# A change to a kernel

A Trainium2 kernel in raw Bass. Each change is traced through the code before it is run; then its result is given, and at the end why.

## The inputs

From the reference program:

~~~python
kernel_name = 'mk_vit_tower_d2_tok_img768_r4_1c9512'
~~~

The reference program's inputs, by name, type and shape:

~~~text
x: float32 [16, 3, 96, 96]
L0_tok_W_proj: float32 [192, 768]
L0_tok_b_proj: float32 [192]
L0_attn_gamma: float32 [192]
L0_attn_beta: float32 [192]
L0_attn_w_qkv: float32 [192, 2304]
L0_attn_w_out: float32 [768, 192]
L0_attn_b_out: float32 [192]
L0_ffn_w_in: float32 [1024, 192]
L0_ffn_g_in: float32 [192]
L0_ffn_w_out: float32 [192, 512]
L0_ffn_g_out: float32 [512]
L1_attn_qkv_weight: float32 [576, 192]
L1_attn_q_bias: float32 [192]
L1_attn_v_bias: float32 [192]
L1_attn_proj_weight: float32 [192, 192]
L1_attn_proj_bias: float32 [192]
L1_attn_ttt_lr_weight: float32 [12, 1, 192]
L1_attn_ttt_lr_bias: float32 [12, 1]
L1_attn_ttt_norm_weight: float32 [12, 16]
L1_attn_ttt_norm_bias: float32 [12, 16]
L1_attn_W1: float32 [12, 16, 16]
L1_attn_b1: float32 [12, 1, 16]
L1_ffn_gate_w: float32 [8, 192]
L1_ffn_w13: float32 [8, 1024, 192]
L1_ffn_w2: float32 [8, 192, 512]
L1_ffn_norm_w: float32 [8, 192]
~~~

## The kernel

This version passes the check below. Parts that the changes do not touch are left out, as marked.

~~~python
import math
from contextlib import ExitStack
import numpy as np
import concourse.bass as bass
from concourse import mybir
F32, F16, U32 = mybir.dt.float32, mybir.dt.float16, mybir.dt.uint32
ALU, ACT, AX = mybir.AluOpType, mybir.ActivationFunctionType, mybir.AxisListType
B, NP, D = 16, 36, 192
T = B * NP
CPP = 768
KC = CPP // 128
NT = -(-T // 128)
HF = D // 2
AH, AD = 12, 64
HP = AH // 2
PAIRS = B // 2
FH = 512
TH, TD = 12, 16
G3 = 3
TT = -(-B // G3)
TR = G3 * NP
E, CAP = 8, int(math.ceil(1.25 * 2 * T / 8))
# ... lines 23 to 26 left out
QCOLS = ((0, T // 2 + 64 - NP), (T // 2 + 64 - NP, T))
PARTS = ((0, 0), (0, 1), (1, 0))
MAGIC = 12582912.0
TABLES = ("tri", "iota", "iota8", "slot", "rowbase", "spare", "early", "tid", "bmask", "hsel", "bd")
# ... lines 31 to 37 left out
def rows_of(i):
    return min(128, T - 128 * i)
def tower(nc, d, out):
    ctx = ExitStack()
    with ctx:
        def sb(name, shape, dt=F32):
            return ctx.enter_context(nc.sbuf_tensor(name, shape, dt))
        def sem(name):
            return ctx.enter_context(nc.semaphore(name))
# ... lines 47 to 96 left out
        sg = carve(at, 4, FH)
# ... lines 98 to 151 left out
        xc = sb("xc", [128, NT, D])
# ... lines 153 to 155 left out
        def row(name, r=128):
            o, n = ROWS[name]
            return rows[0:r, o:o + n]
# ... lines 159 to 168 left out
        bmask = sb("bmask", [TR, G3])
        hsel = sb("hsel", [HF, 2, TH])
        bd = sb("bd", [HF + 1, HF])
        stage_a, stage2 = sb("stage_a", [128, 4 * FH]), sb("stage2", [128, 4, D])
        stage13 = stage_a[0:HF, :].rearrange("p (j n) -> p j n", j=2)
        woraw = arenaK[:, K_W:K_W + HP * D].rearrange("p (k n) -> p k n", k=HP)
        wiq, w2q = sb("wiq", [HF, 2, 2 * FH], F16), sb("w2q", [128, 4, D], F16)
        wa = sb("wa", [HF, 2, 2 * D])
        wb = sb("wb", [HF, 2, 2 * D + TH])
        wkn = sb("wkn", [HF, 2, D])
        w1s = sb("w1s", [HF, 2, TD])
        bdw1 = sb("bdw1", [HF + 1, 2, HF])
        wpj = sb("wpj", [HF, 2, D])
        gateT = sb("gateT", [HF, 2, E])
        st, mv = sb("st", [128, NT, 6]), sb("mv", [128, NT, 2])
        arg, rs, half_ = sb("arg", [128, 2 * NT]), sb("rs", [128, 2 * NT]), sb("mhalf", [128, 2 * NT])
        mx, sm, ri = sb("mx", [128, 2, AH]), sb("sm", [128, 2, AH]), sb("ri", [128, 2, AH])
        am, c1, qs = sb("am", [128, NT]), sb("c1", [128, NT]), sb("qs", [128, NT])
        am2, c2, ssq = sb("am2", [128, NT]), sb("c2", [128, NT]), sb("ssq", [128, NT])
        wsum, mw, sw, mwd = sb("wsum", [128, 2]), sb("mw", [128, 2]), sb("sw", [128, 2]), sb("mwd", [128, 2])
        tail = 4 * (EW13 + EW2)
        hv = [arenaV[0:TR, tail + TT * TH * n:tail + TT * TH * (n + 1)] for n in range(6)]
        sig = arenaV[0:TR, tail + TT * TH * 6:tail + TT * TH * 7].rearrange("p (t h) -> p t h", t=TT)
        rowb = rows[0:TR, 0:2 * D + TH]
        gam2, b1c = row("b_out", TR), row("b1", TR)
        wmean = sb("wmean", [HF, 2])
# ... lines 195 to 201 stand in the diff
        dve_s, act_s, pool_s = sem("dve_step"), sem("act_step"), sem("pool_step")
        ln_arg, ln_pow, ln_x = sem("ln_arg"), sem("ln_pow"), sem("ln_x")
        ld = {}
        def loaded(name):
            name = "tables" if name in TABLES else name
            if name not in ld:
                ld[name] = sem(f"loaded_{name}")
            return ld[name]
# ... lines 210 to 217 stand in the diff
        negated = sem("expert_hi_negated")
        x_hi, x_lo, wv_hi, wv_lo, wqk_hi, wqk_lo, wo_hi, wo_lo = (sem(n) for n in (
            "patch_hi", "patch_lo", "wv_hi", "wv_lo", "wqk_hi", "wqk_lo", "wo_hi", "wo_lo"))
        xn_hi, xn_lo, q_hi, k_hi, v_hi, p_hi, p_lo, ao_hi = (sem(n) for n in (
            "xn_hi", "xn_lo", "q_hi", "k_hi", "v_hi", "p_hi", "p_lo", "ao_hi"))
        tt_sq, tt_var, tt_sqrt, tt_sig, tt_g = (sem(n) for n in (
            "ttt_square", "ttt_var", "ttt_sqrt", "ttt_sigmoid", "ttt_grad"))
        tw_hi, tw_lo, x1_hi = (sem(n) for n in ("ttt_weight_hi", "ttt_weight_lo", "ttt_x_hi"))
        z_squared, e_done, o_done = (sem(n) for n in ("ttt_z_squared", "ttt_rstd_spread", "ttt_out"))
        mk_done, lam, ex1, cw_done, xs_f, xs_hi, xs_done = (sem(n) for n in (
            "mask_done", "logit_gap", "gap_exp", "cw_done", "xs_scaled", "xs_hi", "xs_lo"))
        oh_done, oht_done, z_hi, act_hi, act_lo, yp_done = (sem(n) for n in (
            "onehot", "onehotT", "z_hi", "act_hi", "act_lo", "y_split"))
        cleared, placed, x_stored, picked, tok_done, get_done = (sem(n) for n in (
            "scratch_cleared", "zero_made", "x_rows_stored", "choices_onehot", "tokens_marked", "get_index"))
        gathered = [sem(f"rows_of_choice{x}_gathered") for x in range(2)]
        zr_loaded = [sem(f"rows_of_expert{e}_loaded") for e in range(E)]
        y_stored = [sem(f"y_of_expert{e}_stored") for e in range(E)]
        fin, stored = sem("output_ready"), sem("output_stored")
        use, count = {}, [0] * 8
        ring = [0, list(range(8))]
        def plan(*key, at=None):
            if at is None:
                at = ring[1][ring[0] % len(ring[1])]
                ring[0] += 1
            use[key] = (at, count[at])
            count[at] += 1
# ... lines 245 to 256 left out
        for s in range(PAIRS + 4):
            if 0 <= s - 4:
                plan("PV", s - 4)
            if 0 <= s - 3 < PAIRS:
                plan("PT", s - 3, 0)
                plan("PT", s - 3, 1)
            if s < 3:
                for hp in (2 * s, 2 * s + 1):
                    plan("k", hp, 1)
# ... lines 266 to 273 stand in the diff
        idle_from = count[IDLE]
        ring = [0, [b for b in range(8) if b != IDLE]]
        FFN_ORDER = [("xiT", 0), ("xiT", 1), ("xiT", 2), ("gate", 0), ("gate", 1), ("xiT", 3), ("xiT", 4)] + [
# ... lines 277 to 351 left out
        class Steps:
            def __init__(self, eng, s):
                self.eng, self.s, self.n = eng, s, 0
            def do(self, ins):
                ins.then_inc(self.s, 1)
                self.n += 1
            def settle(self):
                if self.n:
                    self.eng.wait_ge(self.s, self.n)
            def then(self, ins):
                self.do(ins)
                self.settle()
        def expert_high(pool, e):
            if e == 0:
                wait_full(pool, "PV", PAIRS - 1)
            if e == E - 1:
                wait_full(pool, "proj", NT - 1)
            nc.gpsimd.dma_start(w13p[e][:, 0], d["w13"][:, e]).then_inc(expert_loaded[e], 16)
            nc.gpsimd.dma_start(w2p[e][:, 0], d["w2"][:, e]).then_inc(expert_loaded[e], 16)
        def negate_high(act, e):
            act.wait_ge(expert_loaded[e], 32)
            nc.scalar.activation(w13p[e][:, 1], w13p[e][:, 0], ACT.Copy, scale=-1.0).then_inc(negated, 1)
            nc.scalar.activation(w2p[e][:, 1], w2p[e][:, 0], ACT.Copy, scale=-1.0).then_inc(negated, 1)
        def expert_low(pool, e):
            pool.wait_ge(negated, 2 * e + 2)
            nc.gpsimd.dma_start(w13p[e][:, 1], d["w13"][:, e], accum_op=ALU.add).then_inc(expert_loaded[e], 16)
            nc.gpsimd.dma_start(w2p[e][:, 1], d["w2"][:, e], accum_op=ALU.add).then_inc(expert_loaded[e], 16)
        block = ctx.enter_context(nc.Block())
        @block.sync
        def _(sp):
            def load(dst, name, src=None):
                sp.dma_start(dst, d[name] if src is None else src).then_inc(loaded(name), 16)
            for k in range(KC):
                sp.dma_start(xraw[:, k, :], d["xT"][:, k, :]).then_inc(loaded(f"x{k}"), 16)
                sp.dma_start(wpraw[:, k, :], d["wpT"][:, k, :]).then_inc(loaded(f"x{k}"), 16)
# ... lines 387 to 433 left out
        def _(pe):
# ... lines 435 to 446 left out
            pe.wait_ge(loaded("idh"), 16)
            def x_transposed(key, ln, tiles=range(NT)):
                pe.wait_ge(loaded("idf"), 16)
# ... lines 450 to 485 left out
            def output_projection(i):
                pe.wait_ge(wo_lo, 1)
                r = rows_of(i)
                wait_evac(pe, "PV", min(PAIRS - 1, (128 * (i + 1) - 1) // 72))
                bk = claim(pe, "wo", i)
                for hp in range(HP):
                    for n, (a_, w_) in enumerate(PARTS):
                        ins = mm(bk[0:r, 0:D], aoT[:, a_, hp, 128 * i:128 * i + r], woT[:, w_, hp, :],
                                 start=hp + n == 0, stop=hp == HP - 1 and n == 2)
                fills(ins, "wo", i)
# ... lines 496 to 520 left out
            for s in range(PAIRS + 4):
# ... lines 522 to 524 left out
                if 0 <= p < PAIRS:
# ... lines 526 to 530 left out
                        fills(ins, "PT", p, c)
                if s < 3:
                    for hp in (2 * s, 2 * s + 1):
# ... lines 534 to 541 stand in the diff
                for _ in range(n):
                    mm(bank[IDLE][:, :], idh[:, :], tri[:, 0:1].broadcast_to([128, 512]), start=True, stop=True)
            pe.wait_ge(free[IDLE], idle_from)
            pe.wait_ge(loaded("tri"), 16)
            keep_awake(20)
            def xi_transposed(i):
                r = rows_of(i)
                bk = claim(pe, "xiT", i)
                pe.wait_ge(q_ready, i + 1)
# ... lines 551 to 554 left out
            def gate_up(i):
                r = rows_of(i)
                pe.wait_ge(wq_done, 2)
                wait_evac(pe, "xiT", i)
                for key, o in (("gate", FH), ("up", 0)):
                    bk = claim(pe, key, i)
                    for j in range(2):
                        ins = mm(bk[0:r, :], xiT[:, j, 128 * i:128 * i + r], wiq[:, j, o:o + FH], start=j == 0, stop=j == 1)
                    fills(ins, key, i)
            for key, i in FFN_ORDER:
                (xi_transposed if key == "xiT" else gate_up)(i)
# ... lines 566 to 572 stand in the diff
                    ins = mm(bk[0:HF, D * c + HF * j:D * c + HF * j + HF], wkn[:, j, HF * c:HF * c + HF], bdw1[0:HF, j, :],
                             start=True, stop=True)
            fills(ins, "wz")
            for i in range(NT):
# ... lines 577 to 580 left out
                pe.wait_ge(yi_done, i + 1)
# ... lines 582 to 599 left out
            def ttt_linear(grp):
                for key, w, o, n in (("B", wb16, 0, 2 * D + TH), ("A", wa16, D, D)):
# ... lines 602 to 618 left out
            pe.wait_ge(loaded("tables"), 16 * len(TABLES))
            pe.wait_ge(zeroed, 4)
            def weight_gradient(t):
                pe.wait_ge(tt_g, t // 3 + 1)
                wait_evac(pe, "A", t)
                for j in range(2):
                    bk = claim(pe, "gW", t, j)
                    for b in range(G3):
                        ins = mm(bk[0:HF + 1, HF * b:HF * b + HF], Km[:, G3 * t + b, j, :], GG[:, t, HF * j:HF * j + HF],
                                 start=True, stop=True)
# ... lines 629 to 635 stand in the diff
                for j in range(2):
                    wait_evac(pe, "gW", u, j)
                bk = claim(pe, "Z", u)
                for j in range(2):
                    mm(bk[0:HF, TR * j:TR * j + TR], bdw1[:, j, :], q32[:, j, TR * u:TR * u + TR], start=True, stop=False)
# ... lines 641 to 646 left out
            for n in range(2):
# ... lines 648 to 655 left out
                for t in range(3):
                    pe.wait_ge(z_squared, 3 * n + t + 1)
                    for j in range(2):
                        ins = mm(bk[0:TR, TH * t:TH * t + TH], sqf[:, t, j, :], hsel[:, j, :], start=j == 0, stop=j == 1)
# ... lines 660 to 669 left out
            pe.wait_ge(loaded("wpj"), 16)
# ... lines 671 to 686 left out
            pe.wait_ge(loaded("gateT"), 16)
# ... lines 688 to 697 left out
            pe.wait_ge(loaded("tables"), 16 * len(TABLES))
# ... lines 699 to 816 left out
        def _(dve):
            st_ = Steps(dve, dve_s)
            v = nc.vector
            def stats(i, A, c, second=None):
# ... lines 821 to 825 left out
                v.tensor_scalar(arg[0:r, i:i + 1], mv[0:r, i, 1:2], A, c, ALU.mult, ALU.add).then_inc(ln_arg, 1)
            def normalise(n, i, last=True):
                r = rows_of(i)
                dve.wait_ge(ln_pow, n)
                ins = v.tensor_scalar(xc[0:r, i, :], h[0:r, i, :], mv[0:r, i, 0:1], rs[0:r, i:i + 1], ALU.subtract, ALU.mult)
                if last:
                    ins.then_inc(ln_x, 1)
                return ins
            for k in range(KC):
                dve.wait_ge(x_hi, 2 * k + 2)
                v.tensor_tensor(xpT[:, 1, k, :], xraw[:, k, :], xpT[:, 0, k, :], ALU.subtract).then_inc(x_lo, 1)
                v.tensor_tensor(wp16[:, 1, k, :], wpraw[:, k, :], wp16[:, 0, k, :], ALU.subtract).then_inc(x_lo, 1)
            dve.wait_ge(loaded("rows"), 16)
# ... lines 839 to 848 left out
            v.tensor_tensor(wqkv[:, 1, :, 1536:], wqkvraw[:, :, 1536:], wqkv[:, 0, :, 1536:], ALU.subtract).then_inc(wv_lo, 1)
            for i in range(NT):
                r = rows_of(i)
                dve.wait_ge(xn_hi, i + 1)
                v.tensor_tensor(x16[:, 1, :, 128 * i:128 * i + r], xnT[:, :, 128 * i:128 * i + r],
                                x16[:, 0, :, 128 * i:128 * i + r], ALU.subtract).then_inc(xn_lo, 1)
            for n in range(2):
                dve.wait_ge(wqk_hi, n + 1)
                o = slice(768 - 768 * n, 1536 - 768 * n)
                v.tensor_tensor(wqkv[:, 1, :, o], wqkvraw[:, :, o], wqkv[:, 0, :, o], ALU.subtract).then_inc(wqk_lo, 1)
            dve.wait_ge(loaded("w_in"), 16)
            dve.wait_ge(loaded("w_out2"), 16)
            v.tensor_reduce(wsum[0:HF, 0:1], stage13[:, :, :], AX.XY, ALU.add, apply_absolute_value=True).then_inc(wq_part, 1)
            v.tensor_reduce(wsum[:, 1:2], stage2[:, :, :], AX.XY, ALU.add, apply_absolute_value=True).then_inc(wq_part, 1)
            for i in range(NT):
                r = rows_of(i)
                for c in range(2):
                    bk = wait_full(dve, "v", i, c)
                    dve.wait_ge(v_hi, 2 * i + c + 1)
                    frees(v.tensor_tensor(v_sb[0:r, i, 6 * c:6 * c + 6, :, 1], bk[0:r, 0:384].rearrange("p (h c) -> p h c", h=6),
                                          v_sb[0:r, i, 6 * c:6 * c + 6, :, 0], ALU.subtract), "v", i, c)
# ... lines 870 to 872 left out
            st_.settle()
            wait_evac(dve, "wmean")
            st_.do(v.reciprocal(sw[:], mw[:]))
            st_.then(v.tensor_scalar(mwd[:], mw[:], 1.0 / 127.0, None, ALU.mult))
            def kq_low(hp, n):
                bk = wait_full(dve, "k", hp, n)
                dve.wait_ge(k_hi, HP * n + hp + 1)
                for x in range(2):
                    o = slice(64 * x, 64 * x + 64)
                    ins = v.tensor_tensor(Kbd[o, 1, hp, 8 * n:8 * n + 8, NP * x:NP * x + NP],
                                          bk[o, 0:288].rearrange("p (b k) -> p b k", k=NP),
                                          Kbd[o, 0, hp, 8 * n:8 * n + 8, NP * x:NP * x + NP], ALU.subtract)
# ... lines 885 to 887 left out
                o = slice(*QCOLS[n])
                frees(v.scalar_tensor_tensor(out=qT[:, 1, hp, o], in0=bk[:, 0:o.stop - o.start], scalar=AD ** -0.5,
                                             in1=qT[:, 0, hp, o], op0=ALU.mult, op1=ALU.subtract), "q", hp, n)
# ... lines 891 to 921 stand in the diff
                r = rows_of(i)
                bk = wait_full(dve, "wo", i)
                frees(v.tensor_tensor(h[0:r, i, :], bk[0:r, 0:D], h[0:r, i, :], ALU.add), "wo", i)
                wait_evac(dve, "wo", i)
                stats(i, 1.0 + 1e-6, 1e-11)
            dve.wait_ge(hbias, 1)
            for s in range(PAIRS + 4):
                p = s - 1
                if 0 <= p < PAIRS:
                    dve.wait_ge(exped, p + 1)
                    st_.then(v.tensor_reduce(sm[:, p % 2, :], P[:, p % 3, :].rearrange("p (h k) -> p h k", k=NP), AX.X, ALU.add))
                    if p >= 2:
                        dve.wait_ge(normed, p - 1)
                    v.reciprocal(ri[:, p % 2, :], sm[:, p % 2, :]).then_inc(rinved, 1)
                if s < PAIRS:
                    bk = wait_full(dve, "S", s)
                    sv = bk[:, 0:432].rearrange("p (h k) -> p h k", k=NP)
                    st_.then(v.tensor_reduce(mx[:, s % 2, :], sv, AX.X, ALU.max))
                    if s >= 3:
                        dve.wait_ge(p_lo, s - 2)
                    frees(v.tensor_tensor(P[:, s % 3, :].rearrange("p (h k) -> p h k", k=NP), sv,
                                          mx[:, s % 2, :].unsqueeze(2).broadcast_to([128, AH, NP]), ALU.subtract), "S", s)
                p = s - 2
                if 0 <= p < PAIRS:
# ... lines 946 to 948 left out
                    v.tensor_tensor(P16[:, p % 2, 1, :], P[:, p % 3, :], P16[:, p % 2, 0, :], ALU.subtract).then_inc(p_lo, 1)
# ... lines 950 to 953 left out
                if 0 <= p:
# ... lines 955 to 957 left out
                    frees(v.tensor_tensor(aoT[:, 1, :, o], bk[:, 0:432].rearrange("p (h q) -> p h q", h=HP), aoT[:, 0, :, o],
                                          ALU.subtract), "PV", p)
                if s == 3:
                    st_.then(v.tensor_scalar(stage2[:], stage2[:], sw[:, 1:2], 1.0, ALU.mult, ALU.min))
                    v.tensor_scalar(stage2[:], stage2[:], -1.0, MAGIC, ALU.max, ALU.add).then_inc(wq_sum, 1)
                if s == 4:
                    st_.then(v.tensor_scalar(stage13[:], stage13[:], sw[0:HF, 0:1], 1.0, ALU.mult, ALU.min))
                if s == 5:
                    v.tensor_scalar(stage13[:], stage13[:], -1.0, MAGIC, ALU.max, ALU.add).then_inc(wq_sum, 1)
# ... lines 967 to 1002 stand in the diff
                    bk = wait_full(dve, "up", i)
                    wait_evac(dve, "gate", i)
                    if i >= 3:
                        dve.wait_ge(sq_done, i - 2)
                        dve.wait_ge(yg_done, i - 2)
                    frees(v.scalar_tensor_tensor(out=y[0:r, i % 3, :], in0=bk[0:r, :], scalar=c1[0:r, i:i + 1],
                                                 in1=sg[0:r, i % 4, :], op0=ALU.mult, op1=ALU.mult), "up", i)
                if 0 <= s - 2 < NT:
                    i, r = s - 2, rows_of(s - 2)
                    dve.wait_ge(pow2, i + 1)
# ... lines 1013 to 1022 stand in the diff
                    v.tensor_scalar(arg[0:r, NT + i:NT + i + 1], ssq[0:r, i:i + 1], 1.0 / FH, 1e-6, ALU.mult, ALU.add).then_inc(arg2, 1)
                    dve.wait_ge(yg_done, i + 1)
                    st_.do(v.tensor_reduce(am2[0:r, i:i + 1], sg[0:r, i % 4, :], AX.X, ALU.max, apply_absolute_value=True))
                if s == 3:
                    bk = wait_full(dve, "wz")
                    frees(v.tensor_copy(wb[:, :, D:2 * D], bk[0:HF, 0:2 * D].rearrange("p (c n) -> p c n", c=2)), "wz")
                if s == 7:
                    dve.wait_ge(tw_hi, 2)
                    v.tensor_tensor(wb16[:, 1], wb[:, :, :], wb16[:, 0], ALU.subtract).then_inc(tw_lo, 1)
                if 0 <= s - 4:
# ... lines 1033 to 1038 left out
                    if i >= 1:
                        normalise(2 * NT + i, i - 1)
            normalise(3 * NT, NT - 1)
            for i in range(NT):
# ... lines 1043 to 1045 left out
                frees(v.tensor_tensor(xnp[:, 1, :, 128 * i:128 * i + r], bk[0:HF, 0:256].rearrange("p (j n) -> p j n", j=2)[:, :, 0:r],
                                      xnp[:, 0, :, 128 * i:128 * i + r], ALU.subtract), "x1T", i)
            NH3 = 3 * TH
            def heads(ap, n):
                return ap[:, n * NH3:(n + 1) * NH3]
            def flat(x, n):
                return x[:, 3 * n:3 * n + 3, :].rearrange("p t (h c) -> p (t h) c", c=TD)
            def bc(ap):
                return ap.unsqueeze(2).broadcast_to([TR, NH3, TD])
# ... lines 1055 to 1058 left out
            def key_variance(n):
# ... lines 1060 to 1062 left out
                v.tensor_scalar(a, a, 1.0 / TD, 1e-6, ALU.mult, ALU.add).then_inc(tt_var, 1)
# ... lines 1064 to 1080 left out
            def gradient(n):
# ... lines 1082 to 1092 left out
                st_.do(v.tensor_reduce(heads(hv[3], n), gg, AX.X, ALU.add))
                st_.settle()
                st_.then(v.tensor_reduce(heads(hv[4], n), sq, AX.X, ALU.add))
                st_.do(v.tensor_scalar(heads(hv[4], n), heads(hv[4], n), 1.0 / TD, None, ALU.mult))
                st_.do(v.tensor_scalar(heads(hv[3], n), heads(hv[3], n), 1.0 / TD, None, ALU.mult))
                st_.settle()
                dve.wait_ge(tt_sig, n + 1)
                st_.do(v.scalar_tensor_tensor(out=heads(hv[5], n), in0=r_, scalar=-1.0 / (TD * NP),
                                              in1=sig[:, 3 * n:3 * n + 3, :].rearrange("p t h -> p (t h)"), op0=ALU.mult, op1=ALU.mult))
                st_.then(v.tensor_tensor(sq, xh, bc(heads(hv[4], n)), ALU.mult))
                st_.then(v.tensor_tensor(gg, gg, sq, ALU.subtract))
                st_.then(v.tensor_tensor(gg, gg, bc(heads(hv[3], n)), ALU.subtract))
                v.tensor_tensor(gg, gg, bc(heads(hv[5], n)), ALU.mult).then_inc(tt_g, 1)
            def state_variance(n):
                bk = wait_full(dve, "var", n)
                frees(v.tensor_scalar(heads(hv[0], n), bk[0:TR, 0:NH3], 1.0 / TD, 1e-6, ALU.mult, ALU.add), "var", n)
            def rstd_spread(n):
                head_rstd(n, 2 + n + 1)
                rb = heads(hv[1], n).rearrange("p (t h) -> p t h", h=TH).unsqueeze(3).broadcast_to([TR, 3, TH, TD])
                v.tensor_copy(E32[:, 3 * n:3 * n + 3, :].rearrange("p t (h c) -> p t h c", c=TD), rb).then_inc(e_done, 1)
            def output(n):
# ... lines 1114 to 1120 left out
                for j in range(2):
                    c = slice(3 * TR * n, 3 * TR * (n + 1))
                    wait_evac(dve, "R", n, j)
                    ins = v.scalar_tensor_tensor(out=xnT[:, j, c].rearrange("p (t n) -> p t n", t=3),
                                                 in0=q32[0:HF, j, c].rearrange("p (t n) -> p t n", t=3),
                                                 scalar=cols[:, 6 + j:7 + j], in1=zT[:, g_, j, :], op0=ALU.add, op1=ALU.add)
# ... lines 1127 to 1132 stand in the diff
            linear(1)
            key_variance(1)
            for t in range(3):
# ... lines 1136 to 1145 left out
            st_.settle()
            dve.wait_ge(hbias, 2)
            for i in range(NT):
# ... lines 1149 to 1153 left out
                if i >= 1:
                    normalise(3 * NT + i, i - 1)
            normalise(4 * NT, NT - 1)
            for i in range(NT):
                r = rows_of(i)
                v.tensor_scalar(xs[0:r, i, :], h[0:r, i, :], mv[0:r, i, 0:1], rs[0:r, NT + i:NT + i + 1],
                                ALU.subtract, ALU.mult).then_inc(xs_f, 1)
# ... lines 1161 to 1164 left out
            st_.settle()
# ... lines 1166 to 1171 left out
            v.tensor_tensor(wts[:, :, 0], top[:, :, 1], top[:, :, 0], ALU.subtract).then_inc(lam, 1)
            st_.settle()
            st_.then(v.tensor_copy(topf[:], topi[:]))
            dve.wait_ge(loaded("tables"), 16 * len(TABLES))
# ... lines 1176 to 1181 left out
            def x_low(tiles):
                for i in tiles:
                    r = rows_of(i)
                    dve.wait_ge(xs_hi, i + 1)
                    v.tensor_tensor(xsp[0:r, 1, i, :], xs[0:r, i, :], xsp[0:r, 0, i, :], ALU.subtract).then_inc(xs_done, 1)
# ... lines 1187 to 1195 left out
            dve.wait_ge(loaded("tables"), 16 * len(TABLES))
# ... lines 1197 to 1230 left out
            def activated_low(e):
# ... lines 1232 to 1234 left out
                v.tensor_tensor(actp2[e % 2][:, 1], actf[:, :, :], actp2[e % 2][:, 0], ALU.subtract).then_inc(act_lo, 1)
            def routing_weights():
# ... lines 1237 to 1248 left out
                v.tensor_tensor(cwp[:, :, :, 1], cw[:], cwp[:, :, :, 0], ALU.subtract).then_inc(cw_done, 1)
# ... lines 1250 to 1273 left out
            def y_weighed(e):
# ... lines 1275 to 1285 left out
                v.tensor_tensor(yp2[n][:, 1], yf[:, :, :], yp2[n][:, 0], ALU.subtract).then_inc(yp_done, 1)
# ... lines 1287 to 1337 left out
        def _(act):
# ... lines 1339 to 1343 left out
            for k in range(KC):
                act.wait_ge(loaded(f"x{k}"), 32)
                a(xpT[:, 0, k, :], xraw[:, k, :], ACT.Copy).then_inc(x_hi, 1)
                a(wp16[:, 0, k, :], wpraw[:, k, :], ACT.Copy).then_inc(x_hi, 1)
            act.wait_ge(loaded("cols"), 16)
            act.wait_ge(loaded("wv"), 16)
            a(wqkv[:, 0, :, 1536:], wqkvraw[:, :, 1536:], ACT.Copy).then_inc(wv_hi, 1)
            act.wait_ge(loaded("wk"), 16)
            a(wqkv[:, 0, :, 768:1536], wqkvraw[:, :, 768:1536], ACT.Copy).then_inc(wqk_hi, 1)
            for i in range(NT):
                r = rows_of(i)
                bk = wait_full(act, "xnT", i)
                for j in range(2):
                    ins = a(xnT[:, j, 128 * i:128 * i + r], bk[0:HF, 128 * j:128 * j + r], ACT.Identity,
                            scale=cols[:, j:j + 1], bias=cols[:, 2 + j:3 + j])
# ... lines 1359 to 1361 left out
            act.wait_ge(loaded("wq"), 16)
# ... lines 1363 to 1369 left out
            def kq_high(hp, n):
# ... lines 1371 to 1377 left out
                c0, c1 = QCOLS[n]
                a(qT[:, 0, hp, c0:c1], bk[:, 0:c1 - c0], ACT.Copy, scale=AD ** -0.5).then_inc(q_hi, 1)
# ... lines 1380 to 1382 left out
            for s in range(PAIRS + 4):
                p = s - 2
                if 0 <= p < PAIRS:
# ... lines 1386 to 1395 left out
                if 0 <= p < PAIRS:
# ... lines 1397 to 1400 left out
                if s < PAIRS:
# ... lines 1402 to 1404 left out
                if 0 <= p < PAIRS:
# ... lines 1406 to 1410 left out
                if s == 5:
                    act.wait_ge(loaded("woT"), 16)
                    a(woT[:, 0], woraw, ACT.Copy).then_inc(wo_hi, 1)
# ... lines 1414 to 1423 stand in the diff
            def xi_quantised(tiles):
                for i in tiles:
                    r = rows_of(i)
                    act.wait_ge(x_round, i + 1)
                    a(xi[0:r, i, :], xc[0:r, i, :], ACT.Identity, bias=nmagic[0:r, 0:1]).then_inc(q_ready, 1)
# ... lines 1429 to 1432 left out
                            bk[0:HF, :].bitcast(F16)[:, 0:256].rearrange("p (j n) -> p j n", j=2)[:, :, 0:r], ACT.Copy), "xiT", i)
            xi_quantised(range(3))
            for s in range(NT + 3):
# ... lines 1436 to 1441 stand in the diff
                if 0 <= s - 1 < NT:
                    i, r = s - 1, rows_of(s - 1)
                    wait_evac(act, "up", i)
                    if i >= 1:
                        act.wait_ge(sq_done, i)
                    a(junk[0:r, :], y[0:r, i % 3, :], ACT.Square, accum_out=ssq[0:r, i:i + 1]).then_inc(sq_done, 1)
                if 0 <= s - 3:
# ... lines 1449 to 1451 left out
                        wait_full(act, "down", i - 2)
                    frees(a(yiT[:, i % 2, :, 0:r], bk[:, :].bitcast(F16)[:, 0:512].rearrange("p (m n) -> p m n", m=4)[:, :, 0:r],
# ... lines 1454 to 1472 stand in the diff
                    ins = a(Km[:, G3 * t + b, :, 0:HF], bk[0:TR, 0:D].rearrange("p (j n) -> p j n", j=2), ACT.Copy,
                            scale=bmask[:, b:b + 1])
# ... lines 1475 to 1495 left out
            act.wait_ge(loaded("tables"), 16 * len(TABLES))
# ... lines 1497 to 1539 left out
            def z_high(e):
# ... lines 1541 to 1546 left out
                a(zp2[e % 2][:, 0, 1, :], bk[0:HF, CAP:2 * CAP], ACT.Copy, scale=nw[:, 1, e:e + 1]).then_inc(z_hi, 1)
# ... lines 1548 to 1572 left out
            for s in range(E):
# ... lines 1574 to 1585 left out
                if s < 3:
                    negate_high(act, 5 + s)
        @block.gpsimd
        def _(pool):
            st_ = Steps(pool, pool_s)
            g = nc.gpsimd
            g.memset(half_[:], -0.5).then_inc(pool_s, 1)
            g.memset(zero[:], 0.0).then_inc(placed, 1)
            st_.n += 1
# ... lines 1595 to 1601 stand in the diff
            def power(sem_in, n, i, o, sem_out):
                r = rows_of(i)
                pool.wait_ge(sem_in, n)
                g.tensor_tensor(rs[0:r, o + i:o + i + 1], arg[0:r, o + i:o + i + 1], half_[0:r, 0:1], ALU.pow).then_inc(sem_out, 1)
            def weight_low(n, w, w16):
                pool.wait_ge(tw_hi, n + 1)
                g.tensor_tensor(w16[:, 1], w[:, :, :], w16[:, 0], ALU.subtract).then_inc(tw_lo, 1)
            for i in range(NT):
                power(ln_arg, i + 1, i, 0, ln_pow)
# ... lines 1611 to 1615 left out
            pool.wait_ge(loaded("rows"), 16)
            for i in range(NT):
                r = rows_of(i)
                ins = g.tensor_tensor(h[0:r, i, :], h[0:r, i, :], row("b_out", r), ALU.add)
                if i < NT - 1:
                    st_.do(ins)
            ins.then_inc(hbias, 1)
            for p in range(PAIRS):
# ... lines 1624 to 1634 stand in the diff
                    i, r = s, rows_of(s)
                    wait_evac(pool, "up", i)
# ... lines 1637 to 1643 stand in the diff
            pool.wait_ge(ln_x, 2 * NT)
            for i in range(NT):
                r = rows_of(i)
                ins = g.tensor_tensor(h[0:r, i, :], h[0:r, i, :], row("pb", r), ALU.add)
# ... lines 1648 to 1651 left out
            pool.wait_ge(loaded("tables"), 16 * len(TABLES))
            for t in range(TT):
                st_.do(g.tensor_copy(Km[:, G3 * t:G3 * t + G3, :, HF], bmask[:, :].unsqueeze(2).broadcast_to([TR, G3, 2])))
# ... lines 1655 to 1660 stand in the diff
                pool.wait_ge(ln_arg, 3 * NT + i + 1)
                both = [x[0:r, :].rearrange("p (x n) -> p x n", x=2)[:, :, i] for x in (rs, arg, half_)]
                g.tensor_tensor(both[0], both[1], both[2], ALU.pow).then_inc(ln_pow, 1)
# ... lines 1664 to 1670 left out
            for e in range(1, E):
# ... lines 1672 to 1674 left out
                if e == 1:
                    expert_low(pool, 2)
                    expert_low(pool, 3)
                if e == 2:
                    expert_high(pool, E - 1)
                if 3 <= e < E - 1:
                    expert_low(pool, e + 1)
# ... lines 1682 to 1711 left out
        "wa": tiles(qkv[0:2 * D].T, HF),
        "wvT": tiles(qkv[2 * D:].T, HF),
        "wkn": tiles(qkv[D:2 * D], HF),
        "lrT": tiles(x["L1_attn_ttt_lr_weight"].reshape(TH, D).T, HF),
        "w1s": tiles(x["L1_attn_W1"].reshape(D, TD), HF),
# ... lines 1717 to 1747 left out
~~~

## The check

Each version is built for the chip and then run in the instruction-level simulator with its race detector on. The run must end, and the outputs must be finite and agree with the reference within bounds. A version can fail by a data race, a semaphore race, a deadlock, NaN or inf, wrong values, a read of memory that it has not written, or a refusal by the build. The simulator fills memory that was never written with NaN and refuses most reads of bytes that still belong to an earlier tile.

## Change 1, to the kernel above

~~~diff
--- before.py
+++ after.py
@@ -195,7 +195,7 @@
         b1m = sb("b1m", [TR, TH])
         cws, cwx = sb("cws", [SH, len(LATE), 2]), sb("cwx", [SH, len(LATE), 2, 2])
         warm = sb("warm", [128, 1])
-        ones, nmagic = sb("ones", [128, 1]), sb("nmagic", [128, 1])
+        ones, nmagic, pmagic = sb("ones", [128, 1]), sb("nmagic", [128, 1]), sb("pmagic", [128, 1])
         kw = sb("kw", [128, NT])
         free = [sem(f"bank{i}_evacuated") for i in range(8)]
         full = [sem(f"bank{i}_filled") for i in range(8)]
@@ -210,8 +210,9 @@
         zeroed = sem("zeroed")
         v_stored, vbd_loaded = sem("v_stored"), [sem(f"v_of_pair{p}_loaded") for p in range(PAIRS)]
         exped, rinved, normed, hbias = sem("exped"), sem("rinved"), sem("normed"), sem("hbias")
-        x_round, q_ready, yg_done, sq_done, arg2, pow2, y_round, yi_done = (sem(n) for n in (
-            "xi_rounded", "xi_quantised", "y_times_g", "ysq_done", "y_arg", "y_pow", "y_rounded", "yi_quantised"))
+        rows_made = sem("ttt_rows_made")
+        x_round, q_ready, yg_done, sq_done, arg2, pow2, y_scale, c1_done, yi_done = (sem(n) for n in (
+            "xi_rounded", "xi_quantised", "y_times_g", "ysq_done", "y_arg", "y_pow", "y_scale", "c1_done", "yi_quantised"))
         wq_part, wq_sum, wq_done = sem("weight_sums"), sem("weights_rounded"), sem("weights_quantised")
         bdw1_done = sem("bdw1_done")
         expert_loaded = [sem(f"expert{e}_loaded") for e in range(E)]
@@ -266,8 +267,8 @@
                     plan("q", hp, 1)
             if s + 1 < PAIRS:
                 plan("S", s + 1)
-            if s >= PAIRS + 1:
-                plan("wo", s - PAIRS - 1)
+            if PAIRS <= s < PAIRS + 3:
+                plan("wo", s - PAIRS)
         for i in range(3, NT):
             plan("wo", i)
         IDLE = ring[1][ring[0] % 8]
@@ -534,8 +535,8 @@
                         keys_queries(hp, 1)
                 if s + 1 < PAIRS:
                     scores(s + 1)
-                if s >= PAIRS + 1:
-                    output_projection(s - PAIRS - 1)
+                if PAIRS <= s < PAIRS + 3:
+                    output_projection(s - PAIRS)
             for i in range(3, NT):
                 output_projection(i)
             def keep_awake(n):
@@ -566,7 +567,7 @@
                 if (key, i) == ("xiT", 2):
                     keep_awake(3)
             bk = claim(pe, "wz")
-            pe.wait_ge(bdw1_done, 1)
+            pe.wait_ge(bdw1_done, 2)
             pe.wait_ge(loaded("wkn"), 16)
             for c in range(2):
                 for j in range(2):
@@ -629,7 +630,7 @@
                     fills(ins, "gW", t, j)
             def new_state(u):
                 if u == 0:
-                    pe.wait_ge(bdw1_done, 2)
+                    pe.wait_ge(bdw1_done, 3)
                     for j in range(2):
                         for n in range(2):
                             wait_evac(pe, "Q", j, n)
@@ -891,31 +892,20 @@
             dve.wait_ge(zeroed, 1)
             for hp in range(HP):
                 kq_low(hp, 0)
-            def ttt_weights():
-                for name in ("w1s", "bd", "wvT", "wa", "bmask"):
+            def state_weights():
+                for name in ("w1s", "bd"):
                     dve.wait_ge(loaded(name), 16)
+                st_.do(v.tensor_reduce(b1m[:], row("b1", TR).rearrange("p (a b) -> p a b", b=TD), AX.X, ALU.add))
                 st_.then(v.tensor_reduce(wmean[:, :], w1s[:, :, :], AX.X, ALU.add))
+                st_.do(v.tensor_scalar(b1m[:], b1m[:], 1.0 / TD, None, ALU.mult))
                 st_.then(v.tensor_scalar(wmean[:, :], wmean[:, :], 1.0 / TD, None, ALU.mult))
+                st_.do(v.tensor_tensor(b1c[:].rearrange("p (a b) -> p a b", b=TD), row("b1", TR).rearrange("p (a b) -> p a b", b=TD),
+                                       b1m[:].unsqueeze(2).broadcast_to([TR, TH, TD]), ALU.subtract))
                 st_.then(v.tensor_tensor(w1s[:, :, :], w1s[:, :, :], wmean[:, :].unsqueeze(2).broadcast_to([HF, 2, TD]), ALU.subtract))
                 for j in range(2):
-                    ins = v.tensor_tensor(bdw1[0:HF, j, :].rearrange("p (a b) -> p a b", b=TD),
-                                          w1s[:, j, :].unsqueeze(1).broadcast_to([HF, HF // TD, TD]),
-                                          bd[0:HF, :].rearrange("p (a b) -> p a b", b=TD), ALU.mult)
-                    if j == 0:
-                        st_.do(ins)
-                ins.then_inc(bdw1_done, 1)
-                st_.do(v.tensor_tensor(wb[:, :, 0:D], wa[:, :, D:2 * D], wb[:, :, D:2 * D], ALU.subtract))
-                st_.do(v.tensor_tensor(gam2[:], row("tg", TR), row("tg", TR), ALU.mult))
-                st_.do(v.tensor_tensor(rowb[:, 0:D], row("tb", TR), row("vb", TR), ALU.subtract))
-                st_.do(v.tensor_reduce(b1m[:], row("b1", TR).rearrange("p (a b) -> p a b", b=TD), AX.X, ALU.add))
-                st_.settle()
-                st_.do(v.tensor_scalar(b1m[:], b1m[:], 1.0 / TD, None, ALU.mult))
-                st_.do(v.tensor_tensor(rowb[:, 0:D], rowb[:, 0:D], row("tg", TR), ALU.mult))
-                for j in range(2):
-                    st_.do(v.tensor_tensor(wb[:, j, 0:D], wb[:, j, 0:D], row("tg", HF), ALU.mult))
-                st_.settle()
-                st_.then(v.tensor_tensor(b1c[:].rearrange("p (a b) -> p a b", b=TD), row("b1", TR).rearrange("p (a b) -> p a b", b=TD),
-                                         b1m[:].unsqueeze(2).broadcast_to([TR, TH, TD]), ALU.subtract))
+                    v.tensor_tensor(bdw1[0:HF, j, :].rearrange("p (a b) -> p a b", b=TD),
+                                    w1s[:, j, :].unsqueeze(1).broadcast_to([HF, HF // TD, TD]),
+                                    bd[0:HF, :].rearrange("p (a b) -> p a b", b=TD), ALU.mult).then_inc(bdw1_done, 1)
                 st_.do(v.tensor_copy(rowb[:, D:2 * D], b1c[:]))
                 v.tensor_copy(bdw1[HF:HF + 1, :, :].rearrange("p j n -> p (j n)"), b1c[HF:HF + 1, :]).then_inc(bdw1_done, 1)
             def residual(i):
@@ -967,36 +957,30 @@
                 if s == PAIRS - 1:
                     dve.wait_ge(wo_hi, 1)
                     v.tensor_tensor(woT[:, 1], woraw, woT[:, 0], ALU.subtract).then_inc(wo_lo, 1)
-                if s >= PAIRS + 2:
-                    residual(s - PAIRS - 2)
-                if s == PAIRS + 2:
-                    ttt_weights()
-            residual(2)
-            residual(3)
-            for i in range(3):
-                st_.do(normalise(NT + i + 1, i, last=False))
-            residual(4)
+                if s == PAIRS + 1:
+                    state_weights()
+                if s >= PAIRS + 1:
+                    residual(s - PAIRS - 1)
             for g0, g1 in ((0, 3), (3, NT)):
                 c = slice(g0, g1)
-                if g0:
-                    for i in range(g0, g1):
-                        st_.do(normalise(NT + i + 1, i, last=False))
-                st_.settle()
                 for i in range(g0, g1):
                     r = rows_of(i)
-                    st_.do(v.tensor_tensor(xc[0:r, i, :], xc[0:r, i, :], row("g_in", r), ALU.mult))
+                    if g0:
+                        residual(i)
+                    st_.settle()
+                    st_.then(v.scalar_tensor_tensor(out=xc[0:r, i, :], in0=h[0:r, i, :], scalar=mv[0:r, i, 0:1], in1=row("g_in", r),
+                                                    op0=ALU.subtract, op1=ALU.mult))
+                    st_.do(v.tensor_reduce(am[0:r, i:i + 1], xc[0:r, i, :], AX.X, ALU.max, apply_absolute_value=True))
+                dve.wait_ge(ln_pow, NT + g1)
                 st_.settle()
-                for i in range(g0, g1):
-                    r = rows_of(i)
-                    st_.do(v.tensor_reduce(am[0:r, i:i + 1], xc[0:r, i, :], AX.X, ALU.max, apply_absolute_value=True))
-                st_.settle()
+                st_.then(v.tensor_tensor(am[:, c], am[:, c], rs[:, c], ALU.mult))
                 st_.then(v.tensor_scalar(am[:, c], am[:, c], 1e-5, None, ALU.max))
-                st_.do(v.tensor_scalar(c1[:, c], am[:, c], mwd[:, 0:1], None, ALU.mult))
                 st_.then(v.reciprocal(qs[:, c], am[:, c]))
-                st_.then(v.tensor_scalar(qs[:, c], qs[:, c], 127.0, None, ALU.mult))
+                st_.then(v.scalar_tensor_tensor(out=qs[:, c], in0=qs[:, c], scalar=127.0, in1=rs[:, c], op0=ALU.mult, op1=ALU.mult))
                 for i in range(g0, g1):
                     r = rows_of(i)
                     v.tensor_scalar(xc[0:r, i, :], xc[0:r, i, :], qs[0:r, i:i + 1], MAGIC, ALU.mult, ALU.add).then_inc(x_round, 1)
+                v.tensor_scalar(c1[:, c], am[:, c], mwd[:, 0:1], None, ALU.mult).then_inc(c1_done, 1)
             for s in range(NT + 4):
                 if s < NT:
                     i, r = s, rows_of(s)
@@ -1013,10 +997,9 @@
                     st_.settle()
                     rr = rs[0:r, NT + i:NT + i + 1]
                     st_.then(v.tensor_scalar(am2[0:r, i:i + 1], am2[0:r, i:i + 1], rr, 1e-5, ALU.mult, ALU.max))
+                    st_.then(v.reciprocal(qs[0:r, i:i + 1], am2[0:r, i:i + 1]))
+                    v.tensor_scalar(qs[0:r, i:i + 1], qs[0:r, i:i + 1], 127.0, rr, ALU.mult, ALU.mult).then_inc(y_scale, 1)
                     st_.do(v.tensor_scalar(c2[0:r, i:i + 1], am2[0:r, i:i + 1], mwd[0:r, 1:2], None, ALU.mult))
-                    st_.then(v.reciprocal(qs[0:r, i:i + 1], am2[0:r, i:i + 1]))
-                    st_.then(v.tensor_scalar(qs[0:r, i:i + 1], qs[0:r, i:i + 1], 127.0, rr, ALU.mult, ALU.mult))
-                    v.tensor_scalar(sg[0:r, i % 4, :], sg[0:r, i % 4, :], qs[0:r, i:i + 1], MAGIC, ALU.mult, ALU.add).then_inc(y_round, 1)
                 if 0 <= s - 1 < NT:
                     i, r = s - 1, rows_of(s - 1)
                     dve.wait_ge(sq_done, i + 1)
@@ -1127,6 +1110,7 @@
                     if j == 0:
                         st_.do(ins)
                 ins.then_inc(o_done, 1)
+            dve.wait_ge(rows_made, 1)
             linear(0)
             key_variance(0)
             gradient(0)
@@ -1414,10 +1398,8 @@
                 if s == 6:
                     act.wait_ge(wq_sum, 1)
                     a(w2q[:], stage2[:], ACT.Identity, bias=nmagic[:, 0:1]).then_inc(wq_done, 1)
-                if s == 8:
-                    act.wait_ge(wq_sum, 2)
-                    a(wiq[:], stage13[:], ACT.Identity, bias=nmagic[0:HF, 0:1]).then_inc(wq_done, 1)
-            negate_high(act, 0)
+            act.wait_ge(wq_sum, 2)
+            a(wiq[:], stage13[:], ACT.Identity, bias=nmagic[0:HF, 0:1]).then_inc(wq_done, 1)
             table(ACT.Silu)
             act.wait_ge(loaded("wa"), 16)
             a(wa16[:, 0], wa[:, :, :], ACT.Copy).then_inc(tw_hi, 1)
@@ -1436,6 +1418,7 @@
                 if s < NT:
                     i, r = s, rows_of(s)
                     bk = wait_full(act, "gate", i)
+                    act.wait_ge(c1_done, 1 if i < 3 else 2)
                     frees(a(sg[0:r, i % 4, :], bk[0:r, :], ACT.Silu, scale=c1[0:r, i:i + 1]), "gate", i)
                 if s == 0:
                     xi_quantised(range(3, NT))
@@ -1454,19 +1437,22 @@
                             ACT.Copy), "yiT", i)
                 if 0 <= s - 2 < NT:
                     i, r = s - 2, rows_of(s - 2)
-                    act.wait_ge(y_round, i + 1)
+                    act.wait_ge(y_scale, i + 1)
+                    st_.then(a(sg[0:r, i % 4, :], sg[0:r, i % 4, :], ACT.Identity, bias=pmagic[0:r, 0:1], scale=qs[0:r, i:i + 1]))
                     if i >= 2:
                         wait_full(act, "yiT", i - 2)
                     a(yi[0:r, i % 2, :], sg[0:r, i % 4, :], ACT.Identity, bias=nmagic[0:r, 0:1]).then_inc(yi_done, 1)
                 if s == 6:
                     wait_evac(act, "wz")
                     act.wait_ge(loaded("lrT"), 16)
+                    act.wait_ge(rows_made, 1)
                     a(wb16[:, 0], wb[:, :, :], ACT.Copy).then_inc(tw_hi, 1)
             for i in range(NT):
                 r = rows_of(i)
                 bk = wait_full(act, "x1T", i)
                 a(xnp[:, 0, :, 128 * i:128 * i + r], bk[0:HF, 0:256].rearrange("p (j n) -> p j n", j=2)[:, :, 0:r],
                   ACT.Copy).then_inc(x1_hi, 1)
+            negate_high(act, 0)
             def k_masked(t):
                 bk = wait_full(act, "A", t)
                 for b in range(G3):
@@ -1595,7 +1581,9 @@
             st_.do(g.memset(ones16[:], 1.0))
             st_.do(g.memset(ones[:], 1.0))
             st_.do(g.memset(nmagic[:], -MAGIC))
+            st_.do(g.memset(pmagic[:], MAGIC))
             st_.do(g.memset(am[:], 0.0))
+            st_.do(g.memset(rs[:], 1.0))
             st_.do(g.memset(qT[:, :, :, T:], 0.0))
             st_.settle()
             g.memset(arenaK[:, 0:K_W], 0.0).then_inc(zeroed, 1)
@@ -1624,11 +1612,19 @@
                 pool.wait_ge(rinved, p + 1)
                 pv = P[:, p % 3, :].rearrange("p (h k) -> p h k", k=NP)
                 g.tensor_tensor(pv, pv, ri[:, p % 2, :].unsqueeze(2).broadcast_to([128, AH, NP]), ALU.mult).then_inc(normed, 1)
-            expert_high(pool, 0)
+            for name in ("wvT", "wa", "tables"):
+                pool.wait_ge(loaded(name), 16 * len(TABLES) if name == "tables" else 16)
+            st_.do(g.tensor_tensor(rowb[:, 0:D], row("tb", TR), row("vb", TR), ALU.subtract))
+            st_.do(g.tensor_tensor(gam2[:], row("tg", TR), row("tg", TR), ALU.mult))
+            st_.then(g.tensor_tensor(wb[:, :, 0:D], wa[:, :, D:2 * D], wb[:, :, D:2 * D], ALU.subtract))
+            for j in range(2):
+                st_.do(g.tensor_tensor(wb[:, j, 0:D], wb[:, j, 0:D], row("tg", HF), ALU.mult))
+            st_.then(g.tensor_tensor(rowb[:, 0:D], rowb[:, 0:D], row("tg", TR), ALU.mult))
+            pool.sem_inc(rows_made, 1)
             for i in range(NT):
                 power(ln_arg, NT + i + 1, i, 0, ln_pow)
             weight_low(0, wa, wa16)
-            for e in range(1, E - 1):
+            for e in range(E - 1):
                 expert_high(pool, e)
             for s in range(NT + 1):
                 if s < NT:
@@ -1637,7 +1633,6 @@
                     g.tensor_tensor(sg[0:r, i % 4, :], y[0:r, i % 3, :], row("g_out", r), ALU.mult).then_inc(yg_done, 1)
                 if s >= 1:
                     power(arg2, s, s - 1, NT, pow2)
-            expert_low(pool, 0)
             for i in range(NT):
                 power(ln_arg, 2 * NT + i + 1, i, 0, ln_pow)
             g.memset(xnp[:, :, :, T:], 0.0).then_inc(zeroed, 1)
@@ -1655,6 +1650,7 @@
             st_.do(g.memset(q32[0:HF, :, T:], 0.0))
             st_.settle()
             g.memset(q32[HF:HF + 1, :, :], 1.0).then_inc(zeroed, 1)
+            expert_low(pool, 0)
             expert_low(pool, 1)
             for i in range(NT):
                 r = rows_of(i)
~~~

### Trace

1. Hunks in order.
 - Allocation: `pmagic` [128,1]; semaphores `rows_made`, `y_scale`, `c1_done` (`y_round` gone).
 - Plan and PE: "wo" 0..2 move from s=9..11 to s=8..10.
 - PE: `bdw1_done` thresholds become 2 and 3.
 - DVE: `ttt_weights` becomes `state_weights` at s=9; `rowb[:, 0:D]`, `gam2`, `wb[:, :, 0:D]` leave.
 - DVE input quantisation: `xc` scaled without rstd; `rs` enters `am` and `qs`; `c1` last.
 - DVE FFN: `qs` published by `y_scale`; rounding leaves.
 - DVE: `rows_made` wait before `linear(0)`.
 - ACT: `wiq` after the loop; `negate_high(act, 0)` after x1T; `c1_done` wait; rounding of `sg`; `rows_made` wait.
 - Pool: memsets of `pmagic`, `rs`; TTT rows on Pool; `expert_high`/`expert_low` 0 later.

2. Constants: T=576, NT=5, last tile 64 rows, PAIRS=8, TR=108. Added space is a few bytes per partition.

3. Does the earlier "wo" starve? At s=8 PE issues wo 0, waiting `wo_lo` 1 and evacuation of PV 127//72=1. DVE gives `wo_lo` at s=7, from ACT's `wo_hi` at s=5. wo 1 at s=9 needs PV 3, wo 2 at s=10 needs PV 5; PE has issued PV 5 at s=9. DVE drains with `residual(s - PAIRS - 1)`: s=9,10,11 give 0,1,2. The plan uses the same condition as PE. Going back from wo 4 the ring holds wo4, wo3, PV7, wo2, PT7, PT7, PV6, wo1, so IDLE shares wo 1's bank, freed at DVE s=10. No cycle.

4. Residuals 3 and 4 now run only when `g0` is 3, after DVE waited `ln_pow` NT+3=8. Pool's power for i=0..2 needs `ln_arg` 6..8, from residuals 0..2 inside the loop. Powers 3 and 4 need residuals 3 and 4, which come before the wait for NT+5. PE banks held by wo 3 and 4 wait only for DVE here. It closes.

5. Input quantisation, tile 0: the `scalar_tensor_tensor` reads `h` (residual waits `wait_evac(dve, "wo", i)`) and `mv`, whose variance column `stats` has already consumed for `arg`. `st_.then` settles before the reduce; `st_.settle()` precedes `am*rs`. For tile 4, partitions 64..127 of `rs` column 4 have no power write; `g.memset(rs[:], 1.0)` supplies them and is settled before the powers. `am` there is zero, and the 1e-5 floor keeps the reciprocal finite. Algebra: (h-mu)·g·rs·127/max(am·rs,1e-5), the old value up to rounding, as rs is positive.

6. `c1` is now written after `x_round`. ACT waits `c1_done` 1 for tiles 0..2 and 2 for 3,4. DVE's own read as a scalar in "up" is a same-engine read after write, which the Trainium skill's Vector engine page says program order does not cover. It follows `wait_evac(dve, "gate", i)`, which follows ACT's `c1_done` wait; ordered.

7. Rounding on ACT: Pool writes `sg` (`yg_done`), DVE reduces it and settles, writes `qs`, increments `y_scale`; ACT waits i+1, rewrites `sg` in place, settles, reads it into `yi`. The fused affine with bias MAGIC still rounds to an integer in fp32. Slot 0 is rewritten by Silu at s=4, after the settle of the s=3 step, which covers the s=2 read. ACT's `st_` definition is in omitted lines, though `act_step` exists. `c2` is now `do` after `y_scale`; for tile 0 it is written at s=2, read at s=4, and the s=3 settles cover it; tile 4 relies on settles in `stats` (partly omitted) at s=6 and 7.

8. `bdw1_done`: j=0, j=1, then row HF, all from DVE in order. "wz" reads rows 0:HF after 2; `new_state` waits 3. `b1m`, `wmean` and `b1c` pairs are settled by the interleaved `then`. The `bd` wait is only 16 on the shared tables semaphore, as it was before one loop trip later; the printed SP lines do not say when the tables land.

9. Pool rows: wb's subtract settles before the in-place multiplies; `rowb[:, 0:D]` is settled by the same `then`; the last `then` precedes `pool.sem_inc(rows_made, 1)`, so that increment follows completion. `gam2` overwrites row b_out: Pool's own hbias reads are past, since DVE waited `hbias` before the `rinved` that Pool waits on. All operands are SBUF, legal for GpSimd.

10. Does DVE overwrite `wb[:, :, D:2D]` at s=3 while Pool still reads it? Pool settles that subtract before its powers, and DVE has waited `ln_pow` 10. ACT's copy waits `rows_made`; DVE's `tw_lo` waits `tw_hi` 2. `linear(0)` waits `rows_made`. ACT's `bmask` is covered by ACT's own full tables wait, which the diff does not touch.

11. Do DVE's `rowb[:, D:2D]` write at s=9 and Pool's reads of rows tb, vb and tg collide? `rowb` is `rows[0:TR, 0:2*D+TH]`, an alias of rows in the packed table. Formerly DVE read tb and vb before it wrote D:2D; now nothing orders the Pool reads before that write. If vb or tb lies in columns 192..383 this is a race. ROWS is in lines left out, so the printed lines do not decide it.

12. Pool's full tables wait now comes before the LN powers. A hang would need SP to gate a table on later work; those SP lines are omitted. PE already waits for `tri` before FFN work.

13. Expert 0: its loads are issued after the powers; ACT negates after x1T; `expert_low(0)` waits `negated` 2. x1T needs Pool's powers and memsets, all ahead of `expert_low(0)`. Order of `negated` stays 0 first. `wiq` waits `wq_sum` 2, given at DVE s=5; `gate_up` still waits `wq_done` 2.

14. Weighing: every printed dependency is closed. The riskiest new access is Pool's in-place making of `wb` and `rowb`, closed by the settle before `rows_made` and by the `ln_pow` 10 wait. The one open place is the layout of `rows` in step 11, a possible data race. The forecast is a pass with that reservation.

Verdict before the run: it passes the check (chance of passing: 64 in 100).

### Result

The version passed the check. It also gave the right result on a Trainium2 chip.

## Why change 1 passed

A near version read memory that it had not written, or went out of bounds:

~~~text
RuntimeError: Attempt to read data for sbuf tensor rs (id: 44) accessed memory that's partially uninitialized
~~~

From that version to this one:

~~~diff
--- before.py
+++ after.py
@@ -1584,4 +1584,5 @@
             st_.do(g.memset(pmagic[:], MAGIC))
             st_.do(g.memset(am[:], 0.0))
+            st_.do(g.memset(rs[:], 1.0))
             st_.do(g.memset(qT[:, :, :, T:], 0.0))
             st_.settle()
~~~

The easiest break is the second group of the input quantisation, with `c = slice(3, 5)`. The new `v.tensor_tensor(am[:, c], am[:, c], rs[:, c], ALU.mult)` reads all 128 partitions, and so does the later `in1=rs[:, c]`. Pool's `power` writes only `rs[0:r, o + i:o + i + 1]`, and `rows_of(4)` is 576 - 512 = 64. So partitions 64 to 127 of column 4 get nothing from it. The first group, tiles 0 to 2, has 128 rows each and is whole.

`g.memset(rs[:], 1.0)` supplies the missing 64 values. `st_.settle()` completes it before the powers that follow on Pool, and `dve.wait_ge(ln_pow, NT + g1)` puts the read after those powers.

The near version lacks only that line. Its message names tensor `rs` as "partially uninitialized", which fits a column written on 64 of 128 partitions; the message does not name the instruction, and the reader is likely the product with `am`. The rule, that unwritten bytes may as a rule not be read, comes from the check and the message. `am` was already cleared by `g.memset(am[:], 0.0)`. The rows past 64 of tile 4 are not used by the `0:r` slices printed here; the near version on a chip is not run.

The trace in hindsight. Step 5 decided it: it found that "partitions 64..127 of `rs` column 4 have no power write" and named the memset that fills them. Step 14 ranked another access as the riskiest, but the real risk had been closed. Steps 7, 8, 11, 12 and 13 rested partly on left-out lines: ACT's `st_`, settles inside `stats`, arrival of the tables, the layout of `ROWS`, the x1T code. The result settles the doubts of steps 11 and 12 for this version in the check: no race and no hang were reported. The chip run gave the right result, which does not show the layout.

To carry over. When an operation on row slices such as `0:r` is replaced by one on all partitions, check for the short last tile who writes the remaining partitions of each operand, and that this write is complete before the read.
